# A change to a kernel

A Trainium2 kernel in raw Bass. Each change is traced through the code before it is run; then its result is given, and at the end why.

## The inputs

From the reference program:

~~~python
kernel_name = 'mk_seq_postln_d1_jaxref_r2_ef2616'
_drawn_inputs = setup_inputs
def setup_inputs(seed: int=0):
    np.random.seed(seed)
    _w = jnp.asarray
    def _L0_attn_setup():
        import jax, jax.numpy as jnp
        import numpy as np
        B, N, D = (4, 2048, 512)
        H, M = (16, 128)
        DH = D // H
        def _feature_map(t, omega):
            t_omega = jnp.einsum('bhnd,dm->bhnm', t, omega)
            norm_sq = 0.5 * jnp.sum(t * t, axis=-1, keepdims=True)
            return jnp.exp(t_omega - norm_sq)
        key = jax.random.key(seed)
        ks = jax.random.split(key, 6)
        x = jax.random.normal(ks[0], (B, N, D), dtype=jnp.float32)
        Wqkv = jax.random.normal(ks[1], (D, 3 * D), dtype=jnp.float32) * 0.02
        bqkv = jnp.zeros((3 * D,), dtype=jnp.float32)
        Wout = jax.random.normal(ks[2], (D, D), dtype=jnp.float32) * 0.02
        bout = jnp.zeros((D,), dtype=jnp.float32)
        omega = jax.random.normal(ks[3], (DH, M), dtype=jnp.float32)
        return {'x': x, 'Wqkv': Wqkv, 'bqkv': bqkv, 'Wout': Wout, 'bout': bout, 'omega': omega}
    _L0_attn_in = _L0_attn_setup()
    def _L0_ffn_setup():
        import jax, jax.numpy as jnp
        import numpy as np
        R = 64
        key = jax.random.key(seed)
        k1, k2, k3 = jax.random.split(key, 3)
        B, S, D_IN, D_OUT = (8, 2048, 512, 512)
        x = jax.random.normal(k1, (B, S, D_IN), dtype=jnp.float32)
        weight = jax.random.normal(k2, (D_OUT, D_IN), dtype=jnp.float32) * (1.0 / np.sqrt(D_IN))
        disha = jax.random.normal(k3, (R, D_OUT), dtype=jnp.float32) * 0.01
        return {'x': x, 'weight': weight, 'disha': disha}
    _L0_ffn_in = _L0_ffn_setup()
    _d = {'L0_attn_x': _L0_attn_in['x'], 'L0_attn_Wqkv': _L0_attn_in['Wqkv'], 'L0_attn_bqkv': _L0_attn_in['bqkv'], 'L0_attn_Wout': _L0_attn_in['Wout'], 'L0_attn_bout': _L0_attn_in['bout'], 'L0_attn_omega': _L0_attn_in['omega'], 'L0_ffn_weight': _L0_ffn_in['weight'], 'L0_ffn_disha': _L0_ffn_in['disha']}
    _x0 = _d['L0_attn_x']
    _d['L0_attn_x'] = jax.random.normal(jax.random.fold_in(jax.random.key(seed), 1), (8, 2048, 512), dtype=_x0.dtype)
    del _x0
    return _d
def setup_inputs(seed=0):
    import zlib
    import numpy as np
    out = dict(_drawn_inputs(seed))
    spreads = {'L0_attn_bqkv': (0.0, 0.1), 'L0_attn_bout': (0.0, 0.1)}
    factors = {}
    for name, (base, spread) in spreads.items():
        noise = np.random.default_rng([zlib.crc32(name.encode()), seed]).standard_normal(out[name].shape)
        drawn = base * np.exp(spread * noise) if base else spread * noise
        out[name] = jnp.asarray(drawn.astype(out[name].dtype))
    for name, factor in factors.items():
        out[name] = (out[name] * factor).astype(out[name].dtype)
    return out
~~~

## The kernel

This version passes the check below.

~~~python
from contextlib import ExitStack
import concourse.bass as bass
from concourse import mybir
F32 = mybir.dt.float32
F16 = mybir.dt.float16
BF16 = mybir.dt.bfloat16
ALU = mybir.AluOpType
ACT = mybir.ActivationFunctionType
B, N, D = 8, 2048, 512
H, M = 16, 128
DH = D // H
P = 128
CHUNK = 512
CPB = N // CHUNK
TPC = CHUNK // P
KB = D // P
G = D // P
HPG = H // G
HALF = CHUNK // 2
W1 = DH + 1
WS = 16.0
NORM_MIN = -60000.0
STACK = 98
MOVES = 16 * (3 * HPG + 2 * G)
LN_EPS = 1e-5
DEN_EPS = 1e-6
ORDER = """
KP0. KF7' KP0 QN' KF8' KV6' Z0' FF1'. KV7' FF1' AT2' KF9' KV8' KP1. NM6' KP1 KF10' NM7' WO2'. KV9'
WO2' AT3' QF0 KF11' KP2. Y2' KV10' Z1' KP2 QP0. KF12' KV11' QF1 QP0 WO3'. KV12' QF2 KF13' WO3' YT2'
KP3. KF14' QF3 KP3 KV13' QF4 KF15' QP1. KV14' Y3' QF5 KN QF6 QP1 FF2'. QF7 KV15' FF2' KFIN' VP0.
YT3' Z2' VP0 NM0 FF3'. FF3' NM1 VP1. AT0 NM2 VP1 QF8 Z3' KF0 NM3 QP2. QP2 KF1 WO0. KV0 QF9 WO0 KF2
VP2. AT1 KV1 QF10 Y0 VP2 KF3 QF11 WO1. QF12 YT0 KV2 QF13 WO1 QF14 QP3. KF4 QF15 XS QP3 KV3 Y1 VP3.
VP3 KV4 FF0. KF5 NM4 FF0 YT1 KV5 KF6 NM5
"""
ORDER_FIRST = """
KP0. KF7' KP0 KV6' KF8' KP1. KFIN' KV7' KF9' KP1 KV8' KF10' KV9' KP2. KF11' KP2 KF12' KV10' KP3.
KV11' KF13' KP3 KV12' KF14' KV13' KF15' KV14' QP0. QP0 KN VP0. QP1. QP1 VP0 QP2. KV15' QP2 VP1. VP1
VP2. QP3. XS QP3 VP2 KF0 KF1 VP3. KV0 KF2 VP3 KV1 KV2 KF3 KF4 KV3 KF5 KF6 KV4 KV5
"""
ORDER_LAST = """
QN' FF1'. AT2' KF7' NM6' FF1' KV6' KF8' KV7' KF9' Z0' WO2'. KV8' NM7' KF10' KV9' WO2' AT3' KF11' Z1'
QP0. KV10' KF12' QP0 KV11' KV12' Y2' QF0 KF13' KF14' WO3'. YT2' KV13' WO3' QP1. KF15' KV14' QF1 QP1
QF2 Y3' FF2'. YT3' KV15' QF3 KFIN' FF2' QF4 QP2. QF5 QP2 QF6 QF7 Z2' QP3. NM0 QP3 NM1 FF3'. AT0 FF3'
NM2 QF8 NM3 WO0. Z3' QF9 WO0 AT1 QF10 QF11 WO1. Y0 QF12 WO1 QF13 YT0 QF14 QF15 FF0. Y1 FF0 NM4 YT1
NM5
"""
def pieces(text):
    out = []
    for word in text.split():
        kind = word.rstrip(".'0123456789")
        index = int(word[len(kind):].rstrip(".'") or 0)
        halved = kind in ("KP", "VP", "QP", "WO", "FF")
        out.append((kind, index, "first" if word.endswith(".") else "last" if halved else "all",
                    int("'" in word)))
    return out
def later(order, kinds):
    keyed = [(n + kinds.get(p[0], 0) + (0.5 if p[0] in kinds else 0), p) for n, p in enumerate(order)]
    return [p for _, p in sorted(keyed, key=lambda x: x[0])]
PE_ORDERS = [pieces(text) for text in (ORDER_FIRST, ORDER, ORDER_LAST)]
ENDED = [[p for p in order if p[2] != "first"] for order in PE_ORDERS]
DVE_LAGS = {"AT": 1, "FF": 1, "KF": 1, "KP": 1, "QF": 1, "QN": 2, "QP": 1, "VP": 1, "WO": 2, "YT": 2, "Z": 1}
DVE_ORDERS = [later(order, DVE_LAGS) for order in ENDED]
SP_ORDERS = 3 * [pieces("""
XT NRQ' ST0' ST1' STK LX1 LX0 NRK ST2' ST3' LX3 LX2 STQ
""")]
A_KINDS = ("KP", "VP", "KN", "KF", "KV", "KFIN", "XS", "XT", "STK", "NRK")
Q_KINDS = ("QP", "QN", "STQ", "NRQ")
def build(nc, xt, x, wqkv, bqk, bv, wout, bout, omega, wffn, disha, out):
    ctx = ExitStack()
    with ctx:
        def sb(name, shape, dt):
            return ctx.enter_context(nc.sbuf_tensor(name, shape, dt))
        def ps(name):
            return ctx.enter_context(nc.psum_tensor(name, [P, 512], F32))
        def sem(name):
            return ctx.enter_context(nc.semaphore(name))
        wqkv_hi, wqkv_lo = (sb(f"wqkv_{s}", [P, KB, 3 * D], F16) for s in ("hi", "lo"))
        wout_hi, wout_lo = (sb(f"wout_{s}", [P, KB, D], F16) for s in ("hi", "lo"))
        wffn_hi, wffn_lo = (sb(f"wffn_{s}", [P, KB, D], F16) for s in ("hi", "lo"))
        xt_f = sb("xt_f", [P, KB, CHUNK], F32)
        xt_hi, xt_lo = (sb(f"xt_{s}", [P, CPB, KB, CHUNK], F16) for s in ("hi", "lo"))
        t_hi = {s: sb(f"t_hi_{s}", [P, G, CHUNK], F16) for s in "kq"}
        t_lo = {s: sb(f"t_lo_{s}", [P, G, CHUNK], F16) for s in "kq"}
        half_norm = sb("half_norm", [P, 2, CHUNK], F16)
        stack = {s: sb(f"stack_{s}", [P, HPG, G, CHUNK], F16) for s in "kq"}
        squares = {s: sb(f"squares_{s}", [P, G, CHUNK], F32) for s in "kq"}
        k_feat = sb("k_feat", [P, 2, 512], F32)
        k_feat_lo = sb("k_feat_lo", [P, 2, 512], BF16)
        v_hi = sb("v_hi", [P, TPC, H, W1], F16)
        v_lo = sb("v_lo", [P, TPC, H, DH], F16)
        kv_hi = sb("kv_hi", [P, H, W1], BF16)
        kv_lo = sb("kv_lo", [P, H, W1], BF16)
        q_feat = sb("q_feat", [P, H, HALF], F32)
        q_feat_lo = sb("q_feat_lo", [P, H, HALF], BF16)
        den = sb("den", [P, 2, 8], F32)
        attn = sb("attn", [P, D], F32)
        at_hi, at_lo = (sb(f"at_{s}", [P, KB, P], F16) for s in ("hi", "lo"))
        yt_hi, yt_lo = (sb(f"yt_{s}", [P, 2, KB, P], F16) for s in ("hi", "lo"))
        rows = sb("rows", [P, TPC, D], F32)
        stats = sb("stats", [P, 2, 6], F32)
        mean_var = sb("mean_var", [P, 2, 2, 2], F32)
        rstd = sb("rstd", [P, 2, 2], F32)
        minus_half = sb("minus_half", [P, 1], F32)
        bias_qk = sb("bias_qk", [P, 2 * G], F32)
        bias_qk16 = sb("bias_qk16", [P, 2 * G], F32)
        bias_v16 = sb("bias_v16", [P, D], F32)
        bias_out = sb("bias_out", [P, D], F32)
        omega_f = sb("omega_f", [P, M], F32)
        omega_s = sb("omega_s", [P, M], F16)
        norm_w = sb("norm_w", [P, 32], F32)
        ident = sb("ident", [P, P], F32)
        w_stage = q_feat[:, :, :].rearrange("p h n -> p (h n)").rearrange("p (s n) -> p s n", s=2)
        w_place = [w_stage[:, 0, 0:3 * D], w_stage[:, 1, 0:3 * D]] + \
            [squares[s][:, :, :].rearrange("p g n -> p (g n)")[:, 0:3 * D] for s in "kq"] + \
            [w_stage[:, 0, :], w_stage[:, 1, :]]
        kv_f = squares["k"][:, :, :].rearrange("p g n -> p (g n)")[:, 0:H * W1].rearrange(
            "p (h w) -> p h w", w=W1)
        k_feat_hi = k_feat[:, :, :].bitcast(BF16)[:, :, 1::2]
        q_feat_hi = q_feat[:, :, :].bitcast(BF16)[:, :, 1::2]
        kv_ps = [ps("kv_ps0"), ps("kv_ps1")]
        bank_a, bank_kf = ps("bank_a"), ps("bank_kf")
        bank_qf, bank_nm = ps("bank_qf"), ps("bank_nm")
        bank_x, bank_y = ps("bank_x"), ps("bank_y")
        def bank_of(b, kind, i):
            if kind in ("KP", "VP", "KN"):
                return bank_y if isinstance(b, int) and b == 0 and kind != "KN" and i % 2 else bank_a
            return bank_y if kind in ("WO", "FF") else bank_x
        def heads(bank):
            return bank[:, 0:8 * W1].rearrange("p (h w) -> p h w", w=W1)
        SETUP_JOBS = KB + 2
        names = """const_loaded w_hi w_ready pool_const dve_const setup kp_done vp_done kn_done kf_done kv_done
            k_hi k_sq k_lo v_hi_done v_lo_done kn_hi kn_lo k_exp kfl kfin fin_a fin_b fin_c k_stacked
            qp_done qn_done qf_done nm_done at_done wo_done yt_done ff_done q_hi q_sq q_lo qn_hi qn_lo
            q_exp qfl q_stacked den_done rec_done normed at_hi_done at_lo_done yt_hi_done yt_lo_done
            xb_done r1_done st1 ag1 var1 rstd1 y_done r2_done st2 ag2 var2 rstd2 z_done
            xt_loaded xt_hi_done xt_lo_done dve_waited sp_waited""".split()
        S = {n: sem(n) for n in names}
        w_loaded = [sem(f"w_loaded{n}") for n in range(SETUP_JOBS)]
        x_loaded = [sem(f"x_loaded{t}") for t in range(TPC)]
        stored = [sem(f"stored{t}") for t in range(TPC)]
        def wait(eng, name, value):
            if not isinstance(value, int) or value > 0:
                eng.wait_ge(S[name] if isinstance(name, str) else name, value)
        def chunk_of(b, c, kind, back=0):
            first = 0 if kind in A_KINDS else CPB - 1 if kind in Q_KINDS else CPB
            return CPB * b + c - back - first
        def runs(b, c, kind, back=0):
            return not isinstance(b, int) or 0 <= chunk_of(b, c, kind, back) < B * CPB
        def order_at(b):
            return 1 if not isinstance(b, int) else 0 if b <= 0 else 2 if b >= B else 1
        def slots(eng, orders, step):
            def slot(b, c):
                for kind, i, what, back in orders[order_at(b)]:
                    if runs(b, c, kind, back) and (kind != "KFIN" or (c - back) % CPB == CPB - 1):
                        step(b, c - back, kind, i, what)
            def iteration(b):
                for c in range(CPB):
                    slot(b, c)
            iteration(0)
            iteration(1)
            with eng.Fori(2, B) as b:
                iteration(b)
            iteration(B)
            slot(B, CPB)
        block = ctx.enter_context(nc.Block())
        @block.sync
        def _(sp):
            def load_xt(k):
                sp.dma_start(xt_f[:, :, :], xt[k, :, :, :]).then_inc(S["xt_loaded"], 16)
            for kb in range(KB):
                sp.dma_start(w_place[kb], wqkv[kb * P:(kb + 1) * P, :]).then_inc(w_loaded[kb], 16)
                if kb == 1:
                    load_xt(0)
            for r in range(3):
                sp.dma_start(omega_f[DH * r:DH * (r + 1), :], omega).then_inc(S["const_loaded"], 16)
            sp.dma_start(bias_qk[:, :], bqk).then_inc(S["const_loaded"], 16)
            sp.dma_start(bias_v16[:, :], bv.partition_broadcast(P)).then_inc(S["const_loaded"], 16)
            sp.dma_start(bias_out[:, :], bout.partition_broadcast(P)).then_inc(S["const_loaded"], 16)
            for r in range(2):
                sp.dma_start(attn[64 * r:64 * (r + 1), :], disha).then_inc(S["const_loaded"], 16)
            for n, w in ((KB, wout), (KB + 1, wffn)):
                sp.wait_ge(S["w_ready"], n - KB + 1)
                sp.dma_start(w_place[n].rearrange("p (k n) -> p k n", k=KB),
                             w.rearrange("(k p) n -> p k n", p=P)).then_inc(w_loaded[n], 16)
            def carry():
                sp.sem_inc(S["sp_waited"], 1)
            def load_x(b, c, t, n):
                tile = TPC * n + t
                wait(sp, stored[t], 16 * n)
                carry()
                sp.dma_start(rows[:, t, :], x[tile if isinstance(b, int) else sp.snap(tile), :, :]
                             ).then_inc(x_loaded[t], 16)
            def store(b, c, t, n):
                tile = TPC * n + t
                wait(sp, "z_done", tile + 1)
                carry()
                sp.dma_start(out[tile if isinstance(b, int) else sp.snap(tile), :, :], rows[:, t, :]
                             ).then_inc(stored[t], 16)
            def stack_up(s, n, name):
                wait(sp, f"{s}_lo", G * (n + 1))
                carry()
                wait(sp, f"{s}f_done", 16 * n)
                for j in range(HPG):
                    for row, t in enumerate((t_hi[s], t_lo[s], t_hi[s])):
                        sp.dma_start(stack[s][DH * row:DH * (row + 1), j, :, :],
                                     t[DH * j:DH * (j + 1), :, :]).then_inc(S[name], 16)
            def stack_norms(s, n, name):
                wait(sp, f"{s}n_lo", n + 1)
                for g in range(G):
                    for r in range(2):
                        sp.dma_start(stack[s][96 + r:97 + r, :, g, :],
                                     half_norm[32 * g:32 * g + HPG, r, :]).then_inc(S[name], 16)
            def step(b, c, kind, i, what):
                kA, j, jq = 4 * b + c, 4 * b - 4 + c, 4 * b - 3 + c
                if kind == "XT":
                    n = (kA + 1) % (B * CPB)
                    n = n if isinstance(b, int) else sp.snap(n)
                    wait(sp, "xt_lo_done", kA + 1)
                    carry()
                    load_xt(n)
                elif kind == "STK":
                    stack_up("k", kA, "k_stacked")
                elif kind == "NRK":
                    stack_norms("k", kA, "k_stacked")
                elif kind == "STQ":
                    stack_up("q", jq, "q_stacked")
                elif kind == "NRQ":
                    stack_norms("q", jq, "q_stacked")
                elif kind == "LX":
                    load_x(b, c, i, j)
                elif kind == "ST":
                    store(b, c, i, j)
            slots(sp, SP_ORDERS, step)
            for t in range(TPC):
                sp.wait_ge(stored[t], 16 * B * CPB)
            sp.wait_ge(S["xt_loaded"], 16 * (B * CPB + 1))
        @block.tensor
        def _(pe):
            pe.wait_ge(S["setup"], 1)
            pe.wait_ge(S["pool_const"], 2)
            FREED = {"KP": ("k_lo", 4), "VP": ("v_lo_done", 4), "KN": ("kn_lo", 1), "QP": ("q_lo", 4),
                     "QN": ("qn_lo", 1), "AT": ("at_lo_done", 4), "YT": ("yt_lo_done", 4),
                     "WO": ("r1_done", 4), "FF": ("r2_done", 4)}
            def bank_free(b, c, kind, i):
                bank = bank_of(b, kind, i)
                order = ENDED[order_at(b)]
                at = next(n for n, p in enumerate(order) if p[:2] == (kind, i))
                there, order = c + order[at][3], order[:at]
                while not isinstance(b, int) and there > -CPB or isinstance(b, int) and CPB * b + there >= 0:
                    for k, n, _, back in reversed(order):
                        where = b + there // CPB if isinstance(b, int) else b
                        if k in FREED and bank_of(where, k, n) is bank and runs(b, there, k, back):
                            name, per = FREED[k]
                            wait(pe, name, per * chunk_of(b, there, k, back) + n + 1)
                            return
                    there -= 1
                    order = ENDED[order_at(b + there // CPB if isinstance(b, int) else b)]
            def twelve(bank, parts, what, done):
                at = [(kb, s, m) for kb in range(KB) for s, m in (("hi", "hi"), ("lo", "hi"), ("hi", "lo"))]
                for n in (range(0, 6) if what == "first" else range(6, 12)):
                    lhs, rhs = parts(*at[n])
                    last = nc.tensor.matmul(bank[:, :], lhs, rhs, start=n == 0, stop=n == 11)
                if what == "last":
                    last.then_inc(S[done], 1)
            w3, xt_p = {"hi": wqkv_hi, "lo": wqkv_lo}, {"hi": xt_hi, "lo": xt_lo}
            at_p, wo_p = {"hi": at_hi, "lo": at_lo}, {"hi": wout_hi, "lo": wout_lo}
            yt_p, wf_p = [{"hi": yt_hi[:, u, :, :], "lo": yt_lo[:, u, :, :]} for u in range(2)], {"hi": wffn_hi, "lo": wffn_lo}
            def norms(done):
                for g in range(G):
                    last = nc.tensor.matmul(bank_x[32 * g:32 * (g + 1), :] if done == "qn_done" else
                                            bank_a[32 * g:32 * (g + 1), :],
                                            norm_w[:, :], squares[done[0]][:, g, :], start=True, stop=True,
                                            skip_group_check=True)
                last.then_inc(S[done], 1)
            def step(b, c, kind, i, what):
                kA, j, jq = 4 * b + c, 4 * b - 4 + c, 4 * b - 3 + c
                if kind == "KP":
                    if what == "first":
                        if i == 0:
                            wait(pe, "xt_lo_done", kA + 1)
                        bank_free(b, c, kind, i)
                    twelve(bank_of(b, kind, i), lambda kb, s, m: (w3[s][:, kb, D + P * i:D + P * (i + 1)],
                                                     xt_p[m][:, c % CPB, kb, :]), what, "kp_done")
                elif kind == "VP":
                    if what == "first":
                        bank_free(b, c, kind, i)
                    twelve(bank_of(b, kind, i), lambda kb, s, m: (xt_p[s][:, c % CPB, kb, P * i:P * (i + 1)],
                                                     w3[m][:, kb, 2 * D:3 * D]), what, "vp_done")
                elif kind == "KN":
                    wait(pe, "k_sq", G * (kA + 1))
                    bank_free(b, c, kind, i)
                    norms("kn_done")
                elif kind == "KF":
                    t, g = i // G, i % G
                    if i == 0:
                        wait(pe, "k_stacked", MOVES * (kA + 1))
                    wait(pe, "k_exp", 16 * kA + i)
                    for jj in range(HPG):
                        last = nc.tensor.matmul(bank_kf[:, M * jj:M * (jj + 1)],
                                                stack["k"][0:STACK, jj, g, P * t:P * (t + 1)],
                                                omega_s[0:STACK, :], start=True, stop=True)
                    last.then_inc(S["kf_done"], 1)
                elif kind == "KV":
                    t, g = i // G, i % G
                    if g == 0:
                        wait(pe, "v_lo_done", TPC * kA + t + 1)
                    if i == 0 and c == 0:
                        wait(pe, "kfin", b)
                    wait(pe, "kfl", 16 * kA + i + 1)
                    for jj in range(HPG):
                        h = HPG * g + jj
                        o = kv_ps[h // 8]
                        at = W1 * (h % 8)
                        hi = k_feat_hi[:, i % 2, M * jj:M * (jj + 1)]
                        lo = k_feat_lo[:, i % 2, M * jj:M * (jj + 1)]
                        end = c % CPB == CPB - 1 and t == TPC - 1 and h % 8 == 7
                        nc.tensor.matmul(o[:, at:at + W1], hi, v_hi[:, t, h, :],
                                         start=c == 0 and t == 0 and h % 8 == 0, stop=False,
                                         skip_group_check=True)
                        nc.tensor.matmul(o[:, at:at + DH], hi, v_lo[:, t, h, :], start=False, stop=False,
                                         skip_group_check=True)
                        last = nc.tensor.matmul(o[:, at:at + W1], lo, v_hi[:, t, h, :], start=False,
                                                stop=end, skip_group_check=True)
                    last.then_inc(S["kv_done"], 1)
                elif kind == "QP":
                    if isinstance(b, int) and jq == 0 and i == 0 and what == "first":
                        wait(pe, "w_ready", SETUP_JOBS)
                    if what == "first":
                        bank_free(b, c, kind, i)
                    twelve(bank_x, lambda kb, s, m: (w3[s][:, kb, P * i:P * (i + 1)],
                                                     xt_p[m][:, (c + 1) % CPB, kb, :]), what, "qp_done")
                elif kind == "QN":
                    wait(pe, "q_sq", G * (jq + 1))
                    bank_free(b, c, kind, i)
                    norms("qn_done")
                elif kind == "QF":
                    half, pair = i // 8, i % 8
                    if i == 0:
                        wait(pe, "q_stacked", MOVES * (j + 1))
                    wait(pe, "q_exp", 16 * j + i)
                    for e in range(2):
                        hh = 2 * pair + e
                        last = nc.tensor.matmul(bank_qf[:, HALF * e:HALF * (e + 1)], omega_s[0:STACK, :],
                                                stack["q"][0:STACK, hh // G, hh % G,
                                                           HALF * half:HALF * (half + 1)],
                                                start=True, stop=True)
                    last.then_inc(S["qf_done"], 1)
                elif kind == "NM":
                    t, u = i // 2, i % 2
                    wait(pe, "qfl", 16 * j + 8 * (t // 2 + 1))
                    if i == 0:
                        wait(pe, "kfin", b)
                    wait(pe, "normed", 8 * j + i)
                    for hl in range(8):
                        h = 8 * u + hl
                        hh = G * (h % HPG) + h // HPG
                        pos = slice(P * (t % 2), P * (t % 2 + 1))
                        o = bank_nm[:, W1 * hl:W1 * (hl + 1)]
                        nc.tensor.matmul(o, q_feat_hi[:, hh, pos], kv_hi[:, h, :], start=True, stop=False)
                        nc.tensor.matmul(o, q_feat_hi[:, hh, pos], kv_lo[:, h, :], start=False, stop=False)
                        last = nc.tensor.matmul(o, q_feat_lo[:, hh, pos], kv_hi[:, h, :], start=False,
                                                stop=True)
                    last.then_inc(S["nm_done"], 1)
                elif kind in ("AT", "YT"):
                    if kind == "AT":
                        wait(pe, "normed", 8 * j + 2 * i + 2)
                    else:
                        wait(pe, "y_done", TPC * j + i + 1)
                    bank_free(b, c, kind, i)
                    src = attn[:, :] if kind == "AT" else rows[:, i, :]
                    for kb in range(KB):
                        last = nc.tensor.transpose(bank_x[:, P * kb:P * (kb + 1)],
                                                   src[:, P * kb:P * (kb + 1)], ident[:, :])
                    last.then_inc(S["at_done" if kind == "AT" else "yt_done"], 1)
                elif kind in ("WO", "FF"):
                    if what == "first":
                        wait(pe, "at_lo_done" if kind == "WO" else "yt_lo_done", TPC * j + i + 1)
                        bank_free(b, c, kind, i)
                    l, r = (at_p, wo_p) if kind == "WO" else (yt_p[i % 2], wf_p)
                    twelve(bank_y, lambda kb, s, m: (l[s][:, kb, :], r[m][:, kb, :]), what,
                           "wo_done" if kind == "WO" else "ff_done")
            slots(pe, PE_ORDERS, step)
        @block.scalar
        def _(act):
            act.wait_ge(S["setup"], 1)
            def project(s, bank, n, i, first_bias):
                wait(act, f"{s}p_done", G * n + i + 1)
                if i == 0:
                    wait(act, f"{s}_stacked", MOVES * n)
                m = first_bias + i
                nc.scalar.activation(t_hi[s][:, i, :], bank[:, :], ACT.Identity,
                                     bias=bias_qk16[:, m:m + 1]).then_inc(S[f"{s}_hi"], 1)
            def square(s, bank, i, first_bias):
                m = first_bias + i
                nc.scalar.activation(squares[s][:, i, :], bank[:, :], ACT.Square,
                                     bias=bias_qk[:, m:m + 1], scale=1.0 / WS).then_inc(S[f"{s}_sq"], 1)
            def step(b, c, kind, i, what):
                kA, j, jq = 4 * b + c, 4 * b - 4 + c, 4 * b - 3 + c
                if kind == "KP":
                    project("k", bank_of(b, kind, i), kA, i, G)
                    if i == 0:
                        wait(act, "kn_done", kA)
                        if c == 1:
                            wait(act, "kfin", b)
                    square("k", bank_of(b, kind, i), i, G)
                elif kind == "QP":
                    project("q", bank_x, jq, i, 0)
                    if i == 0:
                        wait(act, "qn_done", jq)
                    square("q", bank_x, i, 0)
                elif kind == "VP":
                    wait(act, "vp_done", TPC * kA + i + 1)
                    if i == 0:
                        wait(act, "kv_done", 16 * kA)
                    nc.scalar.activation(v_hi[:, i, :, 0:DH],
                                         bank_of(b, kind, i)[:, :].rearrange("p (h d) -> p h d", d=DH),
                                         ACT.Copy).then_inc(S["v_hi_done"], 1)
                elif kind == "KF":
                    wait(act, "kf_done", 16 * kA + i + 1)
                    wait(act, "kv_done", 16 * kA + i - 1)
                    nc.scalar.activation(k_feat[:, i % 2, :], bank_kf[:, :], ACT.Exp,
                                         scale=1.0 / WS).then_inc(S["k_exp"], 1)
                elif kind == "QF":
                    wait(act, "qf_done", 16 * j + i + 1)
                    if isinstance(b, int) and j == 0 and i == 0:
                        wait(act, "w_ready", SETUP_JOBS)
                    if i % 8 == 0:
                        wait(act, "nm_done", 8 * j + i // 2)
                    pair = i % 8
                    nc.scalar.activation(q_feat[:, 2 * pair:2 * pair + 2, :],
                                         bank_qf[:, :].rearrange("p (e n) -> p e n", e=2), ACT.Exp,
                                         scale=1.0 / WS).then_inc(S["q_exp"], 1)
                elif kind == "AT":
                    wait(act, "at_done", TPC * j + i + 1)
                    wait(act, "wo_done", TPC * j + i)
                    nc.scalar.activation(at_hi[:, :, :], bank_x[:, :].rearrange("p (k n) -> p k n", k=KB),
                                         ACT.Copy).then_inc(S["at_hi_done"], 1)
                elif kind == "YT":
                    wait(act, "yt_done", TPC * j + i + 1)
                    wait(act, "ff_done", TPC * j + i - 1)
                    nc.scalar.activation(yt_hi[:, i % 2, :, :], bank_x[:, :].rearrange("p (k n) -> p k n", k=KB),
                                         ACT.Copy).then_inc(S["yt_hi_done"], 1)
            slots(act, ENDED, step)
        @block.vector
        def _(dve):
            v = nc.vector
            v.memset(norm_w[:, :], 0.0).then_inc(S["dve_const"], 1)
            v.memset(minus_half[:, :], -0.5).then_inc(S["dve_const"], 1)
            v.memset(v_hi[:, :, :, DH:W1], 1.0).then_inc(S["dve_const"], 1)
            v.memset(omega_s[96:98, :], WS).then_inc(S["dve_const"], 1)
            dve.wait_ge(S["dve_const"], 4)
            for j in range(HPG):
                v.memset(norm_w[DH * j:DH * (j + 1), j:j + 1], -0.5).then_inc(S["dve_const"], 1)
            def split_x(slot, k):
                wait(dve, "xt_loaded", 16 * (k + 1))
                v.tensor_copy(xt_hi[:, slot, :, :], xt_f[:, :, :]).then_inc(S["xt_hi_done"], 1)
            def split_w(n, hi, lo):
                v.tensor_scalar(hi, w_place[n], WS, None, ALU.mult).then_inc(S["w_hi"], 1)
                dve.wait_ge(S["w_hi"], n + 1)
                v.scalar_tensor_tensor(out=lo, in0=w_place[n], scalar=WS, in1=hi, op0=ALU.mult,
                                       op1=ALU.subtract).then_inc(S["w_ready"], 1)
            for n in range(KB):
                dve.wait_ge(w_loaded[n], 16)
                split_w(n, wqkv_hi[:, n, :], wqkv_lo[:, n, :])
                if n == 1:
                    split_x(0, 0)
            dve.wait_ge(S["const_loaded"], 16 * 8)
            v.tensor_copy(omega_s[0:96, :], omega_f[0:96, :]).then_inc(S["dve_const"], 1)
            v.tensor_scalar(bias_qk16[:, :], bias_qk[:, :], WS, None, ALU.mult).then_inc(S["dve_const"], 1)
            v.tensor_scalar(bias_v16[:, :], bias_v16[:, :], WS, None, ALU.mult).then_inc(S["dve_const"], 1)
            dve.wait_ge(S["dve_const"], 11)
            v.tensor_tensor(omega_s[64:96, :], omega_f[64:96, :], omega_s[64:96, :],
                            ALU.subtract).then_inc(S["dve_const"], 1)
            dve.wait_ge(S["dve_const"], 12)
            dve.wait_ge(S["w_ready"], KB)
            v.memset(den[:, :, :], 1.0).then_inc(S["setup"], 1)
            for n, hi, lo in ((KB, wout_hi, wout_lo), (KB + 1, wffn_hi, wffn_lo)):
                dve.wait_ge(w_loaded[n], 16)
                if n == KB + 1:
                    for kb in range(KB):
                        at = w_place[n][:, D * kb:D * (kb + 1)]
                        v.tensor_tensor(at, at, attn[:, :], ALU.add).then_inc(S["dve_const"], 1)
                    dve.wait_ge(S["dve_const"], 12 + KB)
                split_w(n, *(w[:, :, :].rearrange("p k n -> p (k n)") for w in (hi, lo)))
            def stats_of(src, ln, u, before, value, s_name, a_name, v_name, n):
                dve.wait_ge(before, value)
                v.bn_stats(stats[:, ln, :], src).then_inc(S[s_name], 1)
                dve.wait_ge(S[s_name], n)
                dve.sem_inc(S["dve_waited"], 1)
                v.bn_aggr(mean_var[:, ln, u, :], stats[:, ln, :]).then_inc(S[a_name], 1)
                dve.wait_ge(S[a_name], n)
                v.tensor_scalar(mean_var[:, ln, u, 1:2], mean_var[:, ln, u, 1:2], LN_EPS, None,
                                ALU.add).then_inc(S[v_name], 1)
            def t_low(s, bank, n, i, first_bias):
                wait(dve, f"{s}_sq", G * n + i + 1)
                if i == 0:
                    wait(dve, f"{s}_stacked", MOVES * n)
                m = first_bias + i
                v.scalar_tensor_tensor(out=t_lo[s][:, i, :], in0=bank[:, :], scalar=bias_qk16[:, m:m + 1],
                                       in1=t_hi[s][:, i, :], op0=ALU.add,
                                       op1=ALU.subtract).then_inc(S[f"{s}_lo"], 1)
            def norm_parts(s, bank, n, k_moved, q_moved):
                wait(dve, f"{s}n_done", n + 1)
                wait(dve, "k_stacked", MOVES * k_moved)
                wait(dve, "q_stacked", MOVES * q_moved)
                v.tensor_scalar(half_norm[:, 0, :], bank[:, :], NORM_MIN, None,
                                ALU.max).then_inc(S[f"{s}n_hi"], 1)
                wait(dve, f"{s}n_hi", n + 1)
                v.scalar_tensor_tensor(out=half_norm[:, 1, :], in0=bank[:, :], scalar=NORM_MIN,
                                       in1=half_norm[:, 0, :], op0=ALU.max,
                                       op1=ALU.subtract).then_inc(S[f"{s}n_lo"], 1)
            def step(b, c, kind, i, what):
                kA, j, jq = 4 * b + c, 4 * b - 4 + c, 4 * b - 3 + c
                n = TPC * j + i + 1
                u = i % 2
                if kind == "KP":
                    t_low("k", bank_of(b, kind, i), kA, i, G)
                elif kind == "QP":
                    t_low("q", bank_x, jq, i, 0)
                elif kind == "KN":
                    norm_parts("k", bank_a, kA, kA, jq)
                elif kind == "QN":
                    norm_parts("q", bank_x, jq, min(kA + 1, B * CPB) if isinstance(b, int) else kA + 1, jq)
                elif kind == "VP":
                    wait(dve, "v_hi_done", TPC * kA + i + 1)
                    if i == 0:
                        wait(dve, "kv_done", 16 * kA)
                    v.tensor_tensor(v_lo[:, i, :, :],
                                    bank_of(b, kind, i)[:, :].rearrange("p (h d) -> p h d", d=DH),
                                    v_hi[:, i, :, 0:DH], ALU.subtract).then_inc(S["v_lo_done"], 1)
                elif kind == "KF":
                    wait(dve, "k_exp", 16 * kA + i + 1)
                    wait(dve, "kv_done", 16 * kA + i - 1)
                    v.tensor_tensor(k_feat_lo[:, u, :], k_feat[:, u, :], k_feat_hi[:, u, :],
                                    ALU.subtract).then_inc(S["kfl"], 1)
                elif kind == "QF":
                    wait(dve, "q_exp", 16 * j + i + 1)
                    if i % 8 == 0:
                        wait(dve, "nm_done", 8 * j + i // 2)
                    at = slice(2 * (i % 8), 2 * (i % 8) + 2)
                    v.tensor_tensor(q_feat_lo[:, at, :], q_feat[:, at, :], q_feat_hi[:, at, :],
                                    ALU.subtract).then_inc(S["qfl"], 1)
                elif kind == "KFIN":
                    wait(dve, "kv_done", 16 * (kA + 1))
                    wait(dve, "nm_done", 8 * (j + 1))
                    wait(dve, "kn_done", kA + 2 if runs(b, c + 1, "KN") else kA + 1)
                    for uu in range(2):
                        src = heads(kv_ps[uu])
                        dst = kv_f[:, 8 * uu:8 * uu + 8, :]
                        v.tensor_tensor(dst[:, :, 0:DH],
                                        bias_v16[:, 256 * uu:256 * (uu + 1)].rearrange("p (h d) -> p h d", d=DH),
                                        src[:, :, DH:W1].to_broadcast([P, 8, DH]),
                                        ALU.mult).then_inc(S["fin_a"], 1)
                        v.tensor_copy(dst[:, :, DH:W1], src[:, :, DH:W1]).then_inc(S["fin_a"], 1)
                    done = b + c // CPB
                    wait(dve, "fin_a", 4 * done + 4)
                    for uu in range(2):
                        dst = kv_f[:, 8 * uu:8 * uu + 8, 0:DH]
                        v.tensor_tensor(dst, heads(kv_ps[uu])[:, :, 0:DH], dst, ALU.add).then_inc(S["fin_b"], 1)
                    wait(dve, "fin_b", 2 * done + 2)
                    v.tensor_copy(kv_hi[:, :, :], kv_f[:, :, :]).then_inc(S["fin_c"], 1)
                    wait(dve, "fin_c", done + 1)
                    v.tensor_tensor(kv_lo[:, :, :], kv_f[:, :, :], kv_hi[:, :, :],
                                    ALU.subtract).then_inc(S["kfin"], 1)
                elif kind == "NM":
                    t, uu = i // 2, i % 2
                    m = 8 * j + i + 1
                    wait(dve, "nm_done", m)
                    src = heads(bank_nm)
                    v.tensor_scalar(den[:, 0, :], src[:, :, DH:W1].rearrange("p h o -> p (h o)"), DEN_EPS,
                                    None, ALU.add).then_inc(S["den_done"], 1)
                    wait(dve, "den_done", m)
                    v.reciprocal(den[:, 1, :], den[:, 0, :]).then_inc(S["rec_done"], 1)
                    wait(dve, "rec_done", m)
                    if uu == 0:
                        wait(dve, "at_done", TPC * j + t)
                    v.tensor_tensor(attn[:, 256 * uu:256 * (uu + 1)].rearrange("p (h d) -> p h d", d=DH),
                                    src[:, :, 0:DH],
                                    den[:, 1, :].rearrange("p (h o) -> p h o", o=1).to_broadcast([P, 8, DH]),
                                    ALU.mult).then_inc(S["normed"], 1)
                elif kind == "AT":
                    wait(dve, "at_hi_done", n)
                    v.tensor_tensor(at_lo[:, :, :], bank_x[:, :].rearrange("p (k n) -> p k n", k=KB),
                                    at_hi[:, :, :], ALU.subtract).then_inc(S["at_lo_done"], 1)
                elif kind == "YT":
                    wait(dve, "yt_hi_done", n)
                    v.tensor_tensor(yt_lo[:, u, :, :], bank_x[:, :].rearrange("p (k n) -> p k n", k=KB),
                                    yt_hi[:, u, :, :], ALU.subtract).then_inc(S["yt_lo_done"], 1)
                elif kind == "WO":
                    wait(dve, "wo_done", n)
                    wait(dve, "xb_done", n)
                    v.scalar_tensor_tensor(out=rows[:, i, :], in0=bank_y[:, :], scalar=1.0 / WS / WS,
                                           in1=rows[:, i, :], op0=ALU.mult,
                                           op1=ALU.add).then_inc(S["r1_done"], 1)
                    stats_of(rows[:, i, :], 0, u, S["r1_done"], n, "st1", "ag1", "var1", n)
                elif kind == "Y":
                    wait(dve, "rstd1", n)
                    v.tensor_scalar(rows[:, i, :], rows[:, i, :], mean_var[:, 0, u, 0:1], rstd[:, 0, u:u + 1],
                                    ALU.subtract, ALU.mult).then_inc(S["y_done"], 1)
                elif kind == "FF":
                    wait(dve, "ff_done", n)
                    v.scalar_tensor_tensor(out=rows[:, i, :], in0=bank_y[:, :], scalar=1.0 / WS,
                                           in1=rows[:, i, :], op0=ALU.mult,
                                           op1=ALU.add).then_inc(S["r2_done"], 1)
                    stats_of(rows[:, i, :], 1, u, S["r2_done"], n, "st2", "ag2", "var2", n)
                elif kind == "Z":
                    wait(dve, "rstd2", n)
                    v.tensor_scalar(rows[:, i, :], rows[:, i, :], mean_var[:, 1, u, 0:1], rstd[:, 1, u:u + 1],
                                    ALU.subtract, ALU.mult).then_inc(S["z_done"], 1)
                elif kind == "XS":
                    wait(dve, "qp_done", G * (kA - 2))
                    split_x((c + 1) % CPB, kA + 1)
            slots(dve, DVE_ORDERS, step)
        @block.gpsimd
        def _(pool):
            nc.gpsimd.memset(ident[:, :], 0.0).then_inc(S["pool_const"], 1)
            pool.wait_ge(S["pool_const"], 1)
            nc.gpsimd.affine_select(out=ident[:, :], in_=ident[:, :], compare_op=ALU.not_equal, fill=1.0,
                                    base=0, pattern=[[-1, P]], channel_multiplier=1
                                    ).then_inc(S["pool_const"], 1)
            pool.wait_ge(S["dve_const"], 4)
            pool.wait_ge(S["const_loaded"], 16 * 8)
            def split_x_low(slot, k):
                wait(pool, "xt_hi_done", k + 1)
                for kb in range(KB):
                    last = nc.gpsimd.tensor_tensor(xt_lo[:, slot, kb, :], xt_f[:, kb, :],
                                                   xt_hi[:, slot, kb, :], ALU.subtract)
                last.then_inc(S["xt_lo_done"], 1)
            def add_bias(j, t):
                wait(pool, x_loaded[t], 16 * (j + 1))
                nc.gpsimd.tensor_tensor(rows[:, t, :], rows[:, t, :], bias_out[:, :],
                                        ALU.add).then_inc(S["xb_done"], 1)
            split_x_low(0, 0)
            BIAS_BEHIND = (("NM", 0), ("NM", 2), ("QF", 12), ("NM", 4))
            def step(b, c, kind, i, what):
                kA, j = 4 * b + c, 4 * b - 4 + c
                if kind in ("WO", "FF"):
                    ln = 0 if kind == "WO" else 1
                    wait(pool, f"var{ln + 1}", TPC * j + i + 1)
                    nc.gpsimd.tensor_tensor(rstd[:, ln, i % 2:i % 2 + 1], mean_var[:, ln, i % 2, 1:2],
                                            minus_half[:, :], ALU.pow).then_inc(S[f"rstd{ln + 1}"], 1)
                elif (kind, i) in BIAS_BEHIND:
                    add_bias(j, BIAS_BEHIND.index((kind, i)))
                elif kind == "XS":
                    split_x_low((c + 1) % CPB, kA + 1)
            slots(pool, ENDED, step)
_OUT_SHAPE = (B, N, D)
def kernel(**inputs):
    import numpy as _np
    import concourse.bacc as _bacc
    from concourse.bass_utils import run_bass_kernel_spmd as _run
    x = _np.ascontiguousarray(inputs["L0_attn_x"])
    n_chunks, n_tiles = B * N // CHUNK, B * N // P
    bqkv = _np.ascontiguousarray(inputs["L0_attn_bqkv"])
    arrays = {
        "xt": _np.ascontiguousarray(x.reshape(n_chunks, CHUNK, KB, P).transpose(0, 3, 2, 1)),
        "x": x.reshape(n_tiles, P, D),
        "wqkv": _np.ascontiguousarray(inputs["L0_attn_Wqkv"]),
        "bqk": _np.ascontiguousarray(bqkv[:2 * D].reshape(2 * G, P).T),
        "bv": _np.ascontiguousarray(bqkv[2 * D:]),
        "wout": _np.ascontiguousarray(inputs["L0_attn_Wout"]),
        "bout": _np.ascontiguousarray(inputs["L0_attn_bout"]),
        "omega": _np.ascontiguousarray(inputs["L0_attn_omega"]),
        "wffn": _np.ascontiguousarray(_np.asarray(inputs["L0_ffn_weight"]).T),
        "disha": _np.ascontiguousarray(inputs["L0_ffn_disha"]),
    }
    nc = _bacc.Bacc("TRN2", target_bir_lowering=False, num_devices=1)
    args = [nc.dram_tensor(n, a.shape, mybir.dt.from_np(a.dtype), kind="ExternalInput").ap()
            for n, a in arrays.items()]
    out = nc.dram_tensor("out", (n_tiles, P, D), F32, kind="ExternalOutput").ap()
    build(nc, *args, out)
    r = _run(nc, [arrays], core_ids=[0])
    return r.results[0]["out"].reshape(_OUT_SHAPE)
~~~

## The check

Each version is built for the chip and then run in the instruction-level simulator with its race detector on. The run must end, and the outputs must be finite and agree with the reference within bounds. A version can fail by a data race, a semaphore race, a deadlock, NaN or inf, wrong values, a read of memory that it has not written, or a refusal by the build. The simulator fills memory that was never written with NaN and refuses most reads of bytes that still belong to an earlier tile.

## Change 1, to the kernel above

~~~diff
--- before.py
+++ after.py
@@ -37,6 +37,11 @@
 KV11' KF13' KP3 KV12' KF14' KV13' KF15' KV14' QP0. QP0 KN VP0. QP1. QP1 VP0 QP2. KV15' QP2 VP1. VP1
 VP2. QP3. XS QP3 VP2 KF0 KF1 VP3. KV0 KF2 VP3 KV1 KV2 KF3 KF4 KV3 KF5 KF6 KV4 KV5
 """
+ORDER_K = """
+KP0. KF7' KP0 KV6' KF8' KP1. KV7' KF9' KP1 KV8' KF10' KP2. KV9' KF11' KP2 KV10' KF12' KP3. KV11' KF13'
+KV12' KP3 KF14' KV13' KF15' KV14' KV15' KN VP0. SJ VP0 SN VP1. VP1 VP2. VP2 XS KF0 VP3. KF1 KV0 VP3
+KF2 KV1 KF3 KV2 KF4 KV3 KF5 KV4 KF6 KV5
+"""
 ORDER_LAST = """
 QN' FF1'. AT2' KF7' NM6' FF1' KV6' KF8' KV7' KF9' Z0' WO2'. KV8' NM7' KF10' KV9' WO2' AT3' KF11' Z1'
 QP0. KV10' KF12' QP0 KV11' KV12' Y2' QF0 KF13' KF14' WO3'. YT2' KV13' WO3' QP1. KF15' KV14' QF1 QP1
@@ -56,14 +61,14 @@
 def later(order, kinds):
     keyed = [(n + kinds.get(p[0], 0) + (0.5 if p[0] in kinds else 0), p) for n, p in enumerate(order)]
     return [p for _, p in sorted(keyed, key=lambda x: x[0])]
-PE_ORDERS = [pieces(text) for text in (ORDER_FIRST, ORDER, ORDER_LAST)]
+PE_ORDERS = [pieces(text) for text in (ORDER_FIRST, ORDER, ORDER_LAST, ORDER_K)]
 ENDED = [[p for p in order if p[2] != "first"] for order in PE_ORDERS]
 DVE_LAGS = {"AT": 1, "FF": 1, "KF": 1, "KP": 1, "QF": 1, "QN": 2, "QP": 1, "VP": 1, "WO": 2, "YT": 2, "Z": 1}
 DVE_ORDERS = [later(order, DVE_LAGS) for order in ENDED]
-SP_ORDERS = 3 * [pieces("""
+SP_ORDERS = 4 * [pieces("""
 XT NRQ' ST0' ST1' STK LX1 LX0 NRK ST2' ST3' LX3 LX2 STQ
 """)]
-A_KINDS = ("KP", "VP", "KN", "KF", "KV", "KFIN", "XS", "XT", "STK", "NRK")
+A_KINDS = ("KP", "VP", "KN", "KF", "KV", "KFIN", "XS", "XT", "STK", "NRK", "SJ", "SN")
 Q_KINDS = ("QP", "QN", "STQ", "NRQ")
 def build(nc, xt, x, wqkv, bqk, bv, wout, bout, omega, wffn, disha, out):
     ctx = ExitStack()
@@ -146,11 +151,15 @@
             return CPB * b + c - back - first
         def runs(b, c, kind, back=0):
             return not isinstance(b, int) or 0 <= chunk_of(b, c, kind, back) < B * CPB
-        def order_at(b):
-            return 1 if not isinstance(b, int) else 0 if b <= 0 else 2 if b >= B else 1
+        def order_at(b, c):
+            if not isinstance(b, int):
+                return 1
+            return 3 if b < 0 or b == 0 and c < CPB - 1 else 0 if b == 0 else 2 if b >= B else 1
+        def shared(b, c):
+            return order_at(b, c) == 3
         def slots(eng, orders, step):
             def slot(b, c):
-                for kind, i, what, back in orders[order_at(b)]:
+                for kind, i, what, back in orders[order_at(b, c)]:
                     if runs(b, c, kind, back) and (kind != "KFIN" or (c - back) % CPB == CPB - 1):
                         step(b, c - back, kind, i, what)
             def iteration(b):
@@ -196,17 +205,17 @@
                 carry()
                 sp.dma_start(out[tile if isinstance(b, int) else sp.snap(tile), :, :], rows[:, t, :]
                              ).then_inc(stored[t], 16)
-            def stack_up(s, n, name):
+            def stack_up(s, n, name, heads):
                 wait(sp, f"{s}_lo", G * (n + 1))
                 carry()
                 wait(sp, f"{s}f_done", 16 * n)
-                for j in range(HPG):
+                for j in heads:
                     for row, t in enumerate((t_hi[s], t_lo[s], t_hi[s])):
                         sp.dma_start(stack[s][DH * row:DH * (row + 1), j, :, :],
                                      t[DH * j:DH * (j + 1), :, :]).then_inc(S[name], 16)
-            def stack_norms(s, n, name):
+            def stack_norms(s, n, name, groups):
                 wait(sp, f"{s}n_lo", n + 1)
-                for g in range(G):
+                for g in groups:
                     for r in range(2):
                         sp.dma_start(stack[s][96 + r:97 + r, :, g, :],
                                      half_norm[32 * g:32 * g + HPG, r, :]).then_inc(S[name], 16)
@@ -219,13 +228,13 @@
                     carry()
                     load_xt(n)
                 elif kind == "STK":
-                    stack_up("k", kA, "k_stacked")
+                    stack_up("k", kA, "k_stacked", range(HPG - 1 if shared(b, c) else HPG))
                 elif kind == "NRK":
-                    stack_norms("k", kA, "k_stacked")
+                    stack_norms("k", kA, "k_stacked", range(G - 2 if shared(b, c) else G))
                 elif kind == "STQ":
-                    stack_up("q", jq, "q_stacked")
+                    stack_up("q", jq, "q_stacked", range(HPG))
                 elif kind == "NRQ":
-                    stack_norms("q", jq, "q_stacked")
+                    stack_norms("q", jq, "q_stacked", range(G))
                 elif kind == "LX":
                     load_x(b, c, i, j)
                 elif kind == "ST":
@@ -243,7 +252,7 @@
                      "WO": ("r1_done", 4), "FF": ("r2_done", 4)}
             def bank_free(b, c, kind, i):
                 bank = bank_of(b, kind, i)
-                order = ENDED[order_at(b)]
+                order = ENDED[order_at(b, c)]
                 at = next(n for n, p in enumerate(order) if p[:2] == (kind, i))
                 there, order = c + order[at][3], order[:at]
                 while not isinstance(b, int) and there > -CPB or isinstance(b, int) and CPB * b + there >= 0:
@@ -254,7 +263,7 @@
                             wait(pe, name, per * chunk_of(b, there, k, back) + n + 1)
                             return
                     there -= 1
-                    order = ENDED[order_at(b + there // CPB if isinstance(b, int) else b)]
+                    order = ENDED[order_at(b + there // CPB if isinstance(b, int) else b, there % CPB)]
             def twelve(bank, parts, what, done):
                 at = [(kb, s, m) for kb in range(KB) for s, m in (("hi", "hi"), ("lo", "hi"), ("hi", "lo"))]
                 for n in (range(0, 6) if what == "first" else range(6, 12)):
@@ -430,6 +439,18 @@
                     nc.scalar.activation(q_feat[:, 2 * pair:2 * pair + 2, :],
                                          bank_qf[:, :].rearrange("p (e n) -> p e n", e=2), ACT.Exp,
                                          scale=1.0 / WS).then_inc(S["q_exp"], 1)
+                elif kind == "SJ":
+                    wait(act, "k_lo", G * (kA + 1))
+                    wait(act, "kf_done", 16 * kA)
+                    for row, t in enumerate((t_hi["k"], t_lo["k"], t_hi["k"])):
+                        act.dma_start(stack["k"][DH * row:DH * (row + 1), HPG - 1, :, :],
+                                      t[DH * (HPG - 1):DH * HPG, :, :]).then_inc(S["k_stacked"], 16)
+                elif kind == "SN":
+                    wait(act, "kn_lo", kA + 1)
+                    for g in range(G - 2, G):
+                        for r in range(2):
+                            act.dma_start(stack["k"][96 + r:97 + r, :, g, :],
+                                          half_norm[32 * g:32 * g + HPG, r, :]).then_inc(S["k_stacked"], 16)
                 elif kind == "AT":
                     wait(act, "at_done", TPC * j + i + 1)
                     wait(act, "wo_done", TPC * j + i)
~~~

### Trace

1. The diff, hunk by hunk.
 - `ORDER_K`: a fourth slot order with no Q pieces and no KFIN, plus new kinds `SJ` and `SN`.
 - `PE_ORDERS`, `SP_ORDERS` and `A_KINDS`: four orders, with SJ and SN counted as A kinds.
 - `order_at(b, c)`: order 3 for b = 0, c = 0..2; order 0 for (0,3); `shared` is true for order 3.
 - `stack_up` and `stack_norms` take a range. In shared slots SP moves heads 0..2 and groups 0..1.
 - `bank_free`: `order_at` takes a slot; this touches waits on bank_a, bank_y and bank_x.
 - ACT: `SJ` sends stack rows 0..95 of head 3, `SN` sends rows 96..97 of groups 2..3; both increment `k_stacked`.

2. Do the counts agree? MOVES = 16*(3*4 + 2*4) = 320. In a shared slot SP issues 3*3 = 9 and 2*2 = 4 DMAs, and ACT issues 3 and 4. The sum is 20, or 320. In slot (0,3) `shared` is false, ENDED[0] has no SJ, and SP issues all 20. For symbolic b, `order_at` gives 1, so shared is false. Every byte of `stack["k"][0:98]` is still written: heads 0..2 plus head 3, groups 0..1 plus 2..3, with every norm DMA covering all heads.

3. Can increments of two chunks mix in `k_stacked`, now fed from two queues? The Trainium skill's DMA page warns that a partial count can be filled by a later DMA. SP's first DMA of chunk n+1 waits `k_lo` at 4*(n+2). That needs ACT's `project`, which at i == 0 waits `MOVES * n` for its own chunk index. For chunk 1 that is 320, the full total of chunk 0. So no chunk-1 increment exists until all 20 of chunk 0 have landed. NRK comes after STK on SP, and SN after SJ on ACT. All waits (`KF`, `project`, `t_low`, `norm_parts`) use whole multiples of 320, so only the complete set meets one.

4. SJ's source bytes. ACT writes `t_hi["k"]`, and DMA issue does not await ACT's datapath. `wait(act, "k_lo", G * (kA + 1))` follows DVE's `t_low`, which waited `k_sq`, itself incremented by the square after the `t_hi` activation in strict FIFO. Both t_hi and t_lo are therefore complete. The overwrite for the next chunk waits on the full `k_stacked` on both ACT and DVE.

5. SJ's destination. Chunk kA-1's readers of head 3 are KF0..15. `wait(act, "kf_done", 16 * kA)` demands all sixteen; at kA = 0 the wait is rightly absent. SN has no kf_done wait of its own, but ACT passed it at SJ in the same slot. SN's source: `kn_lo` at kA+1 comes after both halves of `half_norm`, because DVE waits `kn_hi` before the second. The next KN overwrite waits `k_stacked` at MOVES*kA, which includes SN.

6. Does ACT stall for ever at SJ? ENDED[3] for ACT ends KP3, KF14', KF15', SJ, VP0, SN, VP1. SJ needs DVE's KP3, which with lag 1 stands after KF14's original place and well before KN. DVE's KF14 and KF15 need exps that ACT issues before SJ. DVE's VP0 needs ACT's VP0, but its key puts it after KN. SN needs DVE's KN, which needs `kn_done`. PE's KN comes after KV15', which needs kfl of KF15, earlier on DVE than KN. `q_stacked` with jq = -3..-1 is skipped. Nothing loops back.

7. The KF/KV chain. ACT's KF(i) needs KV(i-2), so PE's KF(i+1) must follow KV(i-2). In ORDER_K, KF9' follows KV6', KF11' follows KV8', KF13' follows KV10', KF14' follows KV11', KF15' follows KV12'. In the current part KF3 follows KV0 and KF6 follows KV3. The pieces are complete: KF0..6 with KF7'..15', and KV0..5 with KV6'..15'. Slot (0,3) begins at KF7' and KV6', so the handover matches.

8. Slot (0,2) to (0,3) to (1,0). KFIN is absent from order 3, but it runs only for a chunk with (c - back) % 4 == 3, which first arises at (1,0), in order 1. QP of jq = 0 is in slot (0,3), order 0. XS in slots 0..2 waits qp_done at no positive value; at (0,3) it waits 4, which PE reaches without needing DVE's XS. The KV0 pieces need `v_lo_done` of VP0 only, which DVE does earlier.

9. v_hi overwrite: VP0 on ACT and DVE still waits kv_done 16*kA, and PE issues KV15' before VP0 in order 3, so that wait is reachable.

10. `bank_free` by hand, slot (0,1). KP0 uses bank_a; nothing earlier in its slot, so there = 0 and order 3: VP2 gives v_lo_done 3. KP1 uses bank_y: VP3 gives v_lo_done 4. KN on bank_a finds KP2: k_lo 7. VP0 finds KN: kn_lo 2. VP1 finds KP3; VP2 finds VP0; VP3 finds VP1. At (1,0), KP0: there = -1, `order_at(0, 3)` = 0, and VP2 gives 4*3+3 = 15. At -2 the lookup is order_at(0,2) = 3, also the order that ran.

11. Is `order_at(b, c)` wrong for primed pieces, whose c is already reduced? Primed kinds calling `bank_free` are QN, AT, YT, WO and FF. At b = 0 none of them runs; QN' first runs at (1,0) with c = -1, and order_at(1,-1) is 1, the order of that slot. For later b the result ignores c.

12. Operands: plain fp16 SBUF-to-SBUF copies on ACT's queue are HWDGE without cast or transpose. Partitions go by dim 0, and the counts match: [32,4,512] on both sides, and 4 partitions × 512 against [1,4,512] as SP's form. The parameter `heads` shadows the PSUM helper only inside `stack_up`. SJ places two waits before a DMA where SP puts `carry()` between; the printed lines give no rule needing it, and both waits precede the DMA on ACT's sequencer.

13. No fault was found. The riskiest new access is SJ's write into head 3 of `stack["k"]` beside two-queue counting; `wait(act, "kf_done", 16 * kA)` and the `MOVES * n` wait in `project` close it. The residual doubt is the back-to-back waits ahead of an ACT DMA. The forecast is a pass.

Verdict before the run: it passes the check (chance of passing: 84 in 100).

### Result

The version passed the check.

## Why change 1 passed

A near version deadlocked:

~~~text
DeadlockException: Deadlock detected!
simulate(): machine quiescent with 39 timeline(s) still parked — deadlock:
  core 0 I-1202: parked on SemWait { wait: SyncWait { sync_type: semaphore, id: 117, ant_name: Some("kn_lo"), wait_mode: sem_ge_imm, wait_value: Some(1), wait_reg: None }, receive_overhead_ns: 29 }
  core 0 I-12192: parked on SemWait { wait: SyncWait { sync_type: semaphore, id: 107, ant_name: Some("vp_done"), wait_mode: sem_ge_imm, wait_value: Some(1), wait_reg: None }, receive_overhead_ns: 8 }
[cut]
~~~

From that version to this one:

~~~diff
--- before.py
+++ after.py
@@ -40,5 +40,5 @@
 ORDER_K = """
 KP0. KF7' KP0 KV6' KF8' KP1. KV7' KF9' KP1 KV8' KF10' KP2. KV9' KF11' KP2 KV10' KF12' KP3. KV11' KF13'
-KV12' KP3 KF14' KV13' KF15' KV14' VP0. KV15' SJ KN VP0 SN VP1. VP1 VP2. VP2 XS KF0 VP3. KF1 KV0 VP3
+KV12' KP3 KF14' KV13' KF15' KV14' KV15' KN VP0. SJ VP0 SN VP1. VP1 VP2. VP2 XS KF0 VP3. KF1 KV0 VP3
 KF2 KV1 KF3 KV2 KF4 KV3 KF5 KV4 KF6 KV5
 """
~~~

The easiest place to break was the PE order of chunk 0 around bank_a. `bank_free` runs when a piece's "first" half is issued, but it searches `ENDED`, which leaves out first halves and keeps last halves and whole pieces such as KN. For VP0 that search finds KN, the latest user of bank_a, and emits a `kn_lo` wait: 1 in slot (0,0). PE must therefore issue KN before `VP0.`.

This version does so: `KV14' KV15' KN VP0. SJ VP0`. The wait then follows the matmuls that lead to `kn_lo`.

The near version has `VP0. KV15' SJ KN VP0`. There PE waits for `kn_lo` 1 ahead of the KN that feeds it through `kn_done` and DVE's `norm_parts`, so it can never pass. The message fits: I-1202 is parked on `kn_lo` 1 and I-12192 on `vp_done` 1. The latter is likely ACT's VP0. I-1202 is PE's wait or SP's `NRK`, which also needs `kn_lo` 1; the message names no engine. ACT's SN stands behind VP0 there, so it is not that wait.

The rule comes from the code. Without that wait, KN would write bank_a between VP0's halves (not run).

On a chip. No chip run of this version is shown, and a pass in the simulator leaves that open.

The trace in hindsight. The forecast was right. Step 10 came closest: it finds that VP0 waits for KN ("VP0 finds KN: kn_lo 2"), right for slot (0,1). It does not check that `VP0.`, where the wait is issued, stands after KN on PE. Step 6 places PE's KN after KV15' and tests SN and SJ, not this wait, so the deciding order is only half covered. Recounted and sound: 20 DMAs and 320 per chunk, k_lo 7, v_lo_done 3, 4 and 15, and the KF/KV pairs. One detail is false and harmless: step 6 says ACT's list "ends" at VP1, but VP2, VP3 and KF0 to KF6 still follow it in `ORDER_K`. The pass settles the doubt about two waits before an ACT DMA, for the simulator only.

To carry over. When a hand-written issue order splits a job into halves and the bank-free wait is derived from the last halves but issued at the first, check that every job the wait names is issued before that first half on the same engine.
